# Four-sample transformer stack with two attentions, three feed-forwards and an adapter

A Trainium2 kernel in raw Bass, and a series of changes to it. Each change is traced through the code, then its result is given.

The kernel runs eight attentions (four samples, two attention layers) one after another, each as 64 units of one head and one 128-row query tile, on a common tick counter. Beside the units, a table of events places norms, projections, feed-forward steps, the expert adapter and loads at fixed ticks; each engine walks the ticks and issues its own steps in order. Queries and keys are split into bf16 parts held in `gT`, sent to DRAM and stacked back; the same `gT` later holds the feed-forward activations. PE writes scores, transposes, context sums and dense results into PSUM banks, ScalarE takes exponentials and Gelu, VectorE takes maxima, norms and residuals, and Pool prepares masks and residual terms. Counting semaphores order steps between engines, and VectorE also waits on its own counts where it reads what it wrote.

## The kernel

This version passes the check below. Parts that the changes do not touch are left out, as marked.

~~~python
from contextlib import ExitStack
import concourse.bass as bass
from concourse import mybir
P = 128
B, S, D, F = 4, 512, 256, 1024
H, DH = 16, 16
NT = S // P
ND = D // P
NF = F // P
A = 64
E16, E8 = 16, 8
GH = 4
HH = H // 2
UNITS = H * NT
QUADS = UNITS // GH
BATCH = 4 * GH
BATCHES = UNITS // BATCH
PT_RING = 8
ROW_RING = 32
BIAS_RING = 6
NEG = -1e30
PARTS_Q = 5
PARTS_K = 3
STACK = [(0, 2, 0, 0), (2, 3, 1, 0), (5, 3, 2, 0)]
ALU = mybir.AluOpType
ACT = mybir.ActivationFunctionType
AX_X = mybir.AxisListType.X
# ... lines 28 to 31 left out
TWO_PI = 6.283185307179586
PI_HI = 6.28125
PI_MID = round((TWO_PI - PI_HI) * 2 ** 23) / 2 ** 23
PI_LO = TWO_PI - PI_HI - PI_MID
PI_LIMIT = 3.1415925
ROUND = 12582912.0
RSQRT_MAGIC = 1597463007.0
ATTENTIONS = [(0, 0), (1, 0), (2, 0), (0, 1), (3, 0), (1, 1), (2, 1), (3, 1)]
ATT = {sl: a for a, sl in enumerate(ATTENTIONS)}
ALL_UNITS = UNITS * len(ATTENTIONS)
BIASED = {a: n for n, a in enumerate(a for a, (_, l) in enumerate(ATTENTIONS) if l == 1)}
TURN_LAG = 2
ACT_LAG = 3
BIAS_AT = 3
VEC_LAG = 3
SUM_AT = 17
VALUES_AT = 8
SPREAD_AT = 21
SPREAD_COPY_AT = 22
NORM_AT = 23
EVENTS = []
SLOTS = 4
RSQRT_STEPS = 4 + 3 * 3
def at(tick, engine, step, *args):
    EVENTS.append((tick, engine, step, args))
def plan_norm(t, s, k):
    for i in range(2):
        at(t + i, "v", "stats", s, k, i)
    for i in range(RSQRT_STEPS):
        at(t + 2 + i // SLOTS, f"v{i % SLOTS}", "rsqrt", s, k, i)
    for i in range(2):
        if k in (3, 4, 5):
            at(t + 3 + i, "v", "apply", s, k, i)
            at(t + 5 + i, "v", "apply_late", s, k, i)
        else:
            at(t + 5, "v", "apply", s, k, i)
    if k == 1:
        at(t + 6, "p", "res_l0", s)
    if k == 6:
        at(t + 6, "p", "res_l3", s)
def plan_turn(t, s, k):
    at(t, "pe", "turn_tokens", s, k)
    at(t + 1, "v", "feature_half", s, k)
    at(t + 1, "a", "feature_half", s, k)
def plan_qkv(t, s, l):
    for c in range(2):
        for i in (2 * c, 2 * c + 1):
            u = t + 6 * c
            at(u + i % 2, "pe", "qk", s, l, i)
            at(u + 1, "a", "hi", s, l, i)
            at(u + 2, "v", "rest", s, l, i)
            at(u + 3, "a", "mid", s, l, i)
            at(u + 4, "v", "lo", s, l, i)
            at(u + 4, "sp", "parts", s, l, i)
    at(t + 2, "pe", "v", s, l, 0)
    at(t + 3, "v", "v", s, l, 0)
    at(t + 4, "pe", "v", s, l, 1)
    at(t + 5, "v", "v", s, l, 1)
def plan_ffn(t, s, f):
    for j, (dt, da) in enumerate(zip((0, 0, 1, 3, 4, 5, 7, 8), (1, 1, 1, 5, 5, 5, 8, 8))):
        at(t + dt, "pe", "hidden", s, f, j)
        at(t + da, "a", "gelu", s, f, j)
    for i in range(NT):
        at(t + 9 + i, "pe", "ff_out", s, f, i)
    at(t + 11, "v", "ff_add", s, f, 0)
    at(t + 13, "v", "ff_add", s, f, 1)
def plan_out(t, s, l):
    for i in range(2):
        at(t + i, "pe", "project", s, l, i)
        at(t + i + 1, "v", "residual", s, l, i)
def qkv0(t, s):
    plan_turn(t, s, 0)
    plan_qkv(t + 3, s, 0)
def block0(t, s):
    plan_turn(t, s, 1)
    plan_ffn(t + 3, s, 0)
    t += 17
    at(t, "pe", "turn_expert", s)
    plan_turn(t, s, 2)
    at(t + 1, "v", "expert", s)
    at(t + 3, "pe", "down", s)
    at(t + 3, "a", "down", s)
    at(t + 5, "pe", "expert", s)
    at(t + 5, "a", "expert", s)
    at(t + 6, "pe", "up", s)
    at(t + 6, "v", "up_add", s, 0)
    at(t + 7, "v", "up_add", s, 1)
def block2(t, s):
    plan_turn(t, s, 3)
    at(t + 1, "p", "res_l2", s)
    plan_ffn(t + 3, s, 1)
def qkv3(t, s):
    plan_turn(t, s, 4)
    plan_qkv(t + 3, s, 1)
def block3(t, s):
    plan_turn(t, s, 5)
    plan_ffn(t + 3, s, 2)
    at(t + 17, "a", "store", s)
def norm(k):
    return lambda t, s: plan_norm(t, s, k)
STACKS_AT = [(-6, 5)] + [(-28, 4)] * 2 + [(-7, 4)] + [(-28, 4)] * 3 + [(-7, 4)]
BESIDE = [
    [(0, norm(0), 1), (6, qkv0, 1), (24, norm(0), 2)],
    [(11, qkv0, 2), (12, norm(1), 0), (23, block0, 0), (48, norm(3), 0), (55, block2, 0), (72, norm(4), 0)],
    [(21, block0, 1), (15, norm(1), 1), (22, norm(5), 0), (46, qkv3, 0), (47, norm(3), 1), (58, block2, 1),
     (54, norm(0), 3), (76, norm(4), 1)],
    [(15, qkv0, 3), (19, norm(1), 2), (27, block0, 2), (28, norm(5), 1), (52, norm(3), 2)],
    [(11, qkv3, 1), (12, norm(6), 0), (23, block2, 2), (40, block3, 0), (41, norm(4), 2), (48, norm(5), 2)],
    [(11, qkv3, 2), (12, norm(1), 3), (23, block0, 3), (48, norm(3), 3)],
    [(11, block2, 3), (12, norm(6), 1), (28, block3, 1), (29, norm(4), 3), (36, norm(5), 3), (45, qkv3, 3)],
    [(9, norm(6), 2), (15, block3, 2)],
    [(9, norm(6), 3), (15, block3, 3)],
]
OUTPUT_AT = [None, 8, 8, 12, 8, 8, 8, 8, 8]
for _a, (_s, _l) in enumerate(ATTENTIONS):
    for _c, _t in enumerate(STACKS_AT[_a]):
        at(UNITS * _a + _t, "a" if _a + _c == 0 else "sp", "stack", _s, _l, _c)
plan_norm(-20, 0, 0)
at(-14, "v", "setup_scale")
qkv0(-14, 0)
at(10, "v", "setup_angles")
at(10, "a", "setup_sin")
at(20, "v", "setup_silu")
at(21, "pe", "setup")
at(22, "v", "setup_weights")
for _a, _stages in enumerate(BESIDE):
    if _a:
        plan_out(UNITS * _a + OUTPUT_AT[_a], *ATTENTIONS[_a - 1])
    for _t, _plan, _s in _stages:
        _plan(UNITS * _a + _t, _s)
def last_tick(engine, step, *args):
    return max(t for t, e, st, a in EVENTS if e == engine and st == step and a[:len(args)] == args)
def first_tick(engine, step, *args):
    return min(t for t, e, st, a in EVENTS if e == engine and st == step and a[:len(args)] == args)
def plan_loads():
    ffns = sorted((first_tick("pe", "hidden", s, f), s, f) for s in range(B) for f in range(3))
    for n, (_, s, f) in enumerate(ffns):
        if n:
            _, s0, f0 = ffns[n - 1]
            at(last_tick("pe", "hidden", s0, f0) + 1, "sp", "w1", s, f)
            at(last_tick("pe", "ff_out", s0, f0) + 1, "sp", "w2", s, f)
        else:
            at(0, "sp", "w1", s, f)
# ... lines 175 to 178 left out
    for s in range(1, B):
        at(last_tick("a", "expert", s - 1) + 1, "sp", "expert", s)
        at(last_tick("a", "feature_half", s - 1, 4) + 1, "sp", "rows", s)
plan_loads()
LAST = max(e[0] for e in EVENTS)
FIRST = min(e[0] for e in EVENTS)
def dense_steps(engine):
    steps = {}
    for t, e, step, args in EVENTS:
        if e == engine:
            steps.setdefault(t, []).append((step, args))
    return steps
def order(engine, step, key):
    found = sorted(((t, n, key(args)) for n, (t, e, st, args) in enumerate(EVENTS) if e == engine and st == step),
                   key=lambda x: x[:2])
    out = {}
    for _, _, k in found:
        out.setdefault(k, len(out))
    return out
TURN = order("pe", "turn_tokens", lambda a: a)
NTH = {(s, k): sum(1 for x in TURN if x[1] == k and TURN[x] < n) for (s, k), n in TURN.items()}
FFN = order("pe", "hidden", lambda a: a[:2])
QKV = order("pe", "qk", lambda a: a[:2])
OUTP = order("pe", "project", lambda a: a[:2])
QKV_BEFORE = {sf: sum(1 for t, e, st, a in EVENTS if e == "pe" and st == "qk" and a[2] == 0 and t < t0)
              for t0, sf in sorted((t, a[:2]) for t, e, st, a in EVENTS if e == "pe" and st == "hidden" and a[2] == 0)}
ADAPT = order("pe", "down", lambda a: a[0])
assert QKV == ATT and OUTP == ATT and all(ADAPT[s] == s for s in range(B))
_gelus = {t for t, e, st, a in EVENTS if st == "gelu"}
ON_ACT = [U % 2 == 1 and not {U + ACT_LAG - 1, U + ACT_LAG - 2} & _gelus for U in range(ALL_UNITS)]
COPIES_A = [sum(ON_ACT[:U]) for U in range(ALL_UNITS + 1)]
LOADS_A = 12
LOADS_B = 9 + 2 * 4 + 6 + 3 + 4 + 1
EXPERT_LOADS = 3
ROW_LOADS = 5
BIAS_PAIRS = UNITS // 2 * len(BIASED)
def build(nc, T, out):
    with ExitStack() as ctx:
        def sb(name, shape, dt=F32):
            return ctx.enter_context(nc.sbuf_tensor(name, shape, dt))
        def sem(name):
            return ctx.enter_context(nc.semaphore(name))
# ... lines 221 to 230 left out
        b2 = [sb(f"b2_{l}", [P, D]) for l in range(2)]
        b1 = [sb(f"b1_{l}", [P, NF]) for l in range(3)]
        norm_w = [sb(f"norm_w{l}", [P, 4]) for l in range(3)]
        w1 = sb("w1", [P, ND, F])
        w2 = sb("w2", [P, NF, D])
        down_t = sb("down_t", [P, ND, A])
        up_t = sb("up_t", [A + 1, D])
# ... lines 238 to 253 left out
        pT = sb("pT", [P, PT_RING, NT, P])
        gT = sb("gT", [P, NF, S])
        bias = sb("bias", [P, BIAS_RING, 2, S])
        prob = sb("prob", [P, 3, S])
        mrow = sb("mrow", [P, ROW_RING])
        rsum = sb("rsum", [P, ROW_RING])
        rinv = sb("rinv", [P, BATCH])
        rwide = sb("rwide", [P, 2, P])
        negmask = sb("negmask", [P, NT, S], BF16)
        maskraw = sb("maskraw", [P, 2, S], U8)
        spread = sb("spread", [P, 2 * P])
        ctxn = sb("ctxn", [P, ND, S])
        parts = [gT[:, 0:3, :].rearrange("p n t -> p (n t)").bitcast(BF16)[:, 3 * S * i:3 * S * (i + 1)]
                 .rearrange("p (n t) -> p n t", t=S) for i in range(2)]
        rest = [gT[:, 6 + i, :] for i in range(2)]
        aT = gT[0:A, 0, :]
        eT = sb("eT", [A + 1, S])
        stats = sb("stats", [P, NT, 6])
        mv = sb("mv", [P, NT, 2])
        rstd = sb("rstd", [P, NT])
        nwt = sb("nwt", [P, 3, NT])
        scratch = bias[:].rearrange("p r h k -> p (r h) k")
        w_ada = scratch[:, 0:2, :]
        b_ada = scratch[0:B, 2, :]
        ada4 = scratch[0:B, 3, :]
        down_raw = scratch[0:A, 4, 0:D]
# ... lines 280 to 283 left out
        q_dram = nc.dram_tensor("q_parts", (H, PARTS_Q, DH, S), BF16).ap()
        k_dram = nc.dram_tensor("k_parts", (H, PARTS_K, DH, S), BF16).ap()
        ada_dram = nc.dram_tensor("ada_rows", (B, 2 * D), F32).ap()
        bank = [ctx.enter_context(nc.psum_tensor(f"bank{i}", [P, S], F32)) for i in range(8)]
# ... lines 288 to 344 left out
        def unit(U):
            a, u = divmod(U, UNITS)
            l = ATTENTIONS[a][1]
            c, t, e, j = u // (2 * NT * GH), u // (2 * GH) % NT, u // GH % 2, u % GH
            return a, l, c, t, e, j, HH * c + 2 * j + e, (t + 1) * P if l == 0 else S
        def bias_pair(U):
            return (BIASED[U // UNITS] * UNITS + U % UNITS) // 2
        def prob_of(U):
            _, l, _, _, _, _, _, n = unit(U)
            return prob[:, U % 3, 0:n] if l == 0 else bias[:, bias_pair(U) % BIAS_RING, U % 2, :]
        def res_count(s, layer):
            name, n = {0: ("res_l0", 2), 2: ("res_l2", 1), 3: ("res_l3", 1)}[layer]
            total = 0
            for _, _, step, args in sorted((t, i, st, a) for i, (t, e, st, a) in enumerate(EVENTS)
                                           if e == "p" and st.startswith("res")):
                total += NT * (2 if step == "res_l0" else 1)
                if step == name and args[0] == s:
                    return total
        def load_bias(eng, n):
            a = [x for x in BIASED if BIASED[x] == n // (UNITS // 2)][0]
            _, _, _, t, _, _, hd, _ = unit(UNITS * a + n % (UNITS // 2) * 2)
            src = T["fside_Bx16xSxS_0"][ATTENTIONS[a][0], hd:hd + 3:2, t * P:(t + 1) * P, :]
            eng.dma_start(bias[:, n % BIAS_RING, :, :], src.rearrange("h p k -> p h k")).then_inc(bias_in[n % BIAS_RING], 16)
        def stack(eng, s, l, c):
            a, hs = ATT[s, l], slice(c * HH, (c + 1) * HH)
            eng.wait_ge(parts_out[2 * c], 16 * PARTS_Q * (a + 1))
            eng.wait_ge(parts_out[2 * c + 1], 16 * PARTS_K * (a + 1))
            if a:
                eng.wait_ge(s_psum, UNITS * (a - 1) + UNITS // 2 * (c + 1))
            for r, k, q0, k0 in STACK:
                rows = slice(r * DH, (r + k) * DH)
# ... lines 376 to 380 left out
        def _(sp):
# ... lines 382 to 393 left out
            for s in range(1, B):
                sp.dma_start(xy[s][:], T["x"][s].rearrange("(t p) d -> p t d", p=P)).then_inc(x_in[s], 16)
            def ffn_source(s, f, part):
                if f == 1:
                    e8 = sp.value_load(idx[0:1, B + s:B + s + 1], min_val=0, max_val=E8 - 1)
                    return T["L2_cond_Wi" if part == 1 else "L2_cond_Wo"][bass.ds(e8, 1)].rearrange("a d f -> (a d) f")
                return T[f"L{0 if f == 0 else 3}_cond_W{part}"]
            def load_w1(s, f):
                n = FFN[s, f]
                if n:
                    sp.wait_ge(f1_psum, NF * n)
                sp.dma_start(w1[:], ffn_source(s, f, 1).rearrange("(c p) n -> p c n", p=P)).then_inc(w1_in, 16)
            def load_w2(s, f):
                n = FFN[s, f]
                if n:
                    sp.wait_ge(f2_psum, 2 * n)
                sp.dma_start(w2[:], ffn_source(s, f, 2).rearrange("(c p) n -> p c n", p=P)).then_inc(w2_in, 16)
            def parts_to_dram(s, l, i):
                a, c, is_k = ATT[s, l], i // 2, i % 2
                hs = slice(c * HH, (c + 1) * HH)
                if a:
                    sp.wait_ge(stack_in[c], 96 * a)
                sp.wait_ge(lo_done, 4 * a + i + 1)
                dram, n = (k_dram, PARTS_K) if is_k else (q_dram, PARTS_Q)
                for j in range(n):
                    sp.dma_start(dram[hs, j].rearrange("h d t -> h (d t)"),
                                 parts[i % 2][:, j % 3, :]).then_inc(parts_out[i], 16)
            def bias_first():
                sp.wait_ge(setup_v, SETUP_V)
                for n in range(BIAS_RING):
                    load_bias(sp, n)
            def expert(s):
                if s:
                    sp.wait_ge(ad_act, 2 * s)
                e16 = sp.value_load(idx[0:1, s:s + 1], min_val=0, max_val=E16 - 1)
                sp.dma_start(exp_w[:], T["L1_cond_expert_W"][bass.ds(e16, 1)].rearrange("a o i -> (a o) i")).then_inc(expert_in, 16)
                sp.dma_start(exp_b[:, 0:1], T["L1_cond_expert_b"][bass.ds(e16, 1)].rearrange("a o -> o a")).then_inc(expert_in, 16)
                sp.dma_start(exp_b[:, 1:2], T["L1_cond_domain_emb"][bass.ds(e16, 1)].rearrange("a o -> o a")).then_inc(expert_in, 16)
            def rows(s):
                if s:
                    sp.wait_ge(hT_a, TURN[s - 1, 4] + 1)
                    sp.wait_ge(hT_v, TURN[s - 1, 4] + 1)
                else:
                    sp.wait_ge(ada_out, 16)
                e8 = sp.value_load(idx[0:1, B + s:B + s + 1], min_val=0, max_val=E8 - 1)
                sp.dma_start(b1[1][:], T["L2_cond_bi"][bass.ds(e8, 1)].rearrange("a (j p) -> p (a j)", p=P)).then_inc(rows_in, 16)
                for j, name in enumerate(["L2_cond_bo", "L2_cond_gamma", "L2_cond_beta"]):
                    sp.dma_start(l2row[:, j, :], T[name][bass.ds(e8, 1)].rearrange("a d -> (a d)").partition_broadcast(P)).then_inc(rows_in, 16)
                sp.dma_start(ada[:], ada_dram[s].partition_broadcast(P)).then_inc(rows_in, 16)
            steps = dense_steps("sp")
            do = {"parts": parts_to_dram, "stack": lambda s, l, c: stack(sp, s, l, c), "w1": load_w1, "w2": load_w2,
                  "expert": expert, "rows": rows, "bias_first": bias_first}
            sp.wait_ge(load_a, 16 * LOADS_A)
            for U in range(FIRST, LAST + 1):
                V = U - BIAS_AT
# ... lines 449 to 454 left out
        def _(pool):
            n_const = [0]
            def const(ins):
                n_const[0] += 1
                ins.then_inc(consts, 1)
                pool.wait_ge(consts, n_const[0])
# ... lines 461 to 464 left out
            def late(dst, src):
                pool.dma_start(dst, src).then_inc(load_b, 16)
# ... lines 467 to 505 left out
            pool.wait_ge(setup_p, 1)
            pool.tensor_scalar(wq[1][:], wq[1][:], 0.25, None, ALU.mult).then_inc(setup_p, 1)
            pool.wait_ge(setup_p, 2)
            pool.tensor_scalar(bqk[1][:, 0:4:2], bqk[1][:, 0:4:2], 0.25, None, ALU.mult).then_inc(setup_p, 1)
            pool.wait_ge(setup_p, 3)
            pool.wait_ge(setup_v, SETUP_ADA)
            pool.dma_start(ada_dram, ada4).then_inc(ada_out, 16)
            pooled = [0]
            def res(ins):
                pooled[0] += 1
                ins.then_inc(res_pool, 1)
            def res_landed():
                pool.wait_ge(res_pool, pooled[0])
            def res_l0(s):
                pool.wait_ge(tok[1], NT * NTH[s, 1] + NT)
                for t in range(NT):
                    res(pool.tensor_tensor(x1[:, t, :], x1[:, t, :], xy[s][:, t, :], ALU.subtract))
                res_landed()
                for t in range(NT):
                    res(pool.tensor_tensor(x1[:, t, :], x1[:, t, :], b2[0][:], ALU.add))
                res_landed()
            def res_l2(s):
                pool.wait_ge(rows_in, 16 * ROW_LOADS * (s + 1))
                pool.wait_ge(t_psum, TURN[s, 3] + 1)
                for t in range(NT):
                    res(pool.tensor_tensor(xy[s][:, t, :], xy[s][:, t, :], l2row[:, 0, :], ALU.add))
                res_landed()
            def res_l3(s):
                pool.wait_ge(tok[5], NT * NTH[s, 5] + NT)
                for t in range(NT):
                    res(pool.tensor_tensor(xy[s][:, t, :], xy[s][:, t, :], b2[1][:], ALU.add))
                res_landed()
            def mask_load(m):
                pool.dma_start(maskraw[:, m % 2, :],
                               T["mask_Bx1xSxS_bk0"][m // NT, 0, m % NT * P:(m % NT + 1) * P, :]).then_inc(mask_in[m % 2], 16)
            def mask_term(m):
                pool.wait_ge(mask_in[m % 2], 16 * (m // 2 + 1))
                for keys in (slice(0, PIECE), slice(PIECE, S)):
                    pool.tensor_scalar(negmask[:, m % NT, keys], maskraw[:, m % 2, keys], NEG, None, ALU.mult).then_inc(mask_neg, 1)
                pool.wait_ge(mask_neg, 2 * (m + 1))
                if m + 2 < NT * B:
                    mask_load(m + 2)
            def mask_pair(n, t):
                pool.wait_ge(bias_in[n % BIAS_RING], 16 * (n // BIAS_RING + 1))
                for i in range(PIECES):
                    keys = slice(i % 2 * PIECE, (i % 2 + 1) * PIECE)
                    b_n = bias[:, n % BIAS_RING, i // 2, keys]
                    pool.tensor_tensor(b_n, b_n, negmask[:, t, keys], ALU.add).then_inc(masked, 1)
                pool.wait_ge(masked, PIECES * (n + 1))
# ... lines 555 to 557 left out
            for U in range(FIRST, LAST + 1):
                V = U + MASK_AHEAD
# ... lines 560 to 567 left out
        def _(act):
            def exponentials(U):
                a, l, c, t, e, j, hd, n = unit(U)
                act.wait_ge(max_done, U + 1)
                if l == 0:
                    if U >= 3:
                        act.wait_ge(pt_psum, U - 2)
                    act.activation(prob_of(U), score_bank[U % 2][:, 0:n], ACT.Exp, bias=mrow[:, U % ROW_RING:U % ROW_RING + 1],
                                   accum_out=rsum[:, U % ROW_RING:U % ROW_RING + 1]).then_inc(p_done, 1)
                else:
                    act.activation(prob_of(U), prob_of(U), ACT.Exp, scale=-1.0, bias=mrow[:, U % ROW_RING:U % ROW_RING + 1],
                                   accum_out=rsum[:, U % ROW_RING:U % ROW_RING + 1]).then_inc(p_done, 1)
            def copy(U):
                a, l, c, t, e, j, hd, n = unit(U)
                act.wait_ge(pt_psum, U + 1)
                if U >= PT_RING:
                    act.wait_ge(ctx_psum, (U - PT_RING) // GH + 1)
                act.activation(pT[:, U % PT_RING, 0:n // P, :],
                               turn_bank[U % 2][:, 0:n].rearrange("p (k q) -> p k q", q=P),
                               ACT.Identity).then_inc(pt_a, 1)
            def spread_copy(p):
                act.wait_ge(spread_psum, p + 1)
                if p:
                    act.wait_ge(ctx_norm, p)
                act.activation(spread[:], ctx_bank[:, 2 * P:4 * P], ACT.Identity).then_inc(spread_done, 1)
            def feature_half(s, k):
                act.wait_ge(t_psum, TURN[s, k] + 1)
                w = {0: 0, 1: 1, 5: 2}.get(k)
                if w is None:
                    act.activation(hT[:, 0, :], dense_bank[0][:], ACT.Identity).then_inc(hT_a, 1)
                else:
                    act.activation(hT[:, 0, :], dense_bank[0][:], ACT.Identity, scale=norm_w[w][:, 0:1],
                                   bias=norm_w[w][:, 2:3]).then_inc(hT_a, 1)
            def hi(s, l, i):
                a = ATT[s, l]
                act.wait_ge(qk_psum, 4 * a + i + 1)
                n = PARTS_K if i % 2 else PARTS_Q
                if i >= 2:
                    act.wait_ge(parts_out[i - 2], 16 * n * (a + 1))
                elif a:
                    act.wait_ge(parts_out[i + 2], 16 * n * a)
                act.activation(parts[i % 2][:, 0, :], dense_bank[QK_BANK[i]][:], ACT.Identity,
                               bias=bqk[l][:, i:i + 1]).then_inc(hi_done, 1)
            def mid(s, l, i):
                act.wait_ge(rest_done, 4 * ATT[s, l] + i + 1)
                act.activation(parts[i % 2][:, 1, :], rest[i % 2], ACT.Identity).then_inc(mid_done, 1)
            def gelu(s, f, j):
                n = FFN[s, f]
                if j == 0:
                    for i in (2, 3):
                        act.wait_ge(parts_out[i], 16 * (PARTS_K if i % 2 else PARTS_Q) * QKV_BEFORE[s, f])
                if f == 1 and j == 0:
                    act.wait_ge(rows_in, 16 * ROW_LOADS * (s + 1))
                act.wait_ge(f1_psum, NF * n + j + 1)
                act.activation(gT[:, j, :], dense_bank[FF_BANK[j]][:], ACT.Gelu_apprx_sigmoid if f == 2 else ACT.Gelu,
                               bias=b1[f][:, j:j + 1]).then_inc(g_done, 1)
            def down(s):
                act.wait_ge(ad_psum, 5 * ADAPT[s] + 2)
                act.activation(aT, dense_bank[0][0:A, :], ACT.Gelu, bias=down_b[:]).then_inc(ad_act, 1)
            def expert(s):
                act.wait_ge(ad_psum, 5 * ADAPT[s] + 3)
                act.wait_ge(ad_wt, 2 * ADAPT[s] + 2)
                act.activation(eT[0:A, :], dense_bank[1][0:A, :], ACT.Identity, bias=exp_b[:, 2:3]).then_inc(ad_act, 1)
            def store(s):
                act.wait_ge(ff_done, 2 * FFN[s, 2] + 2)
                act.dma_start(out[s].rearrange("(t p) d -> p t d", p=P), xy[s][:]).then_inc(stored, 16)
            def setup_sin():
                act.wait_ge(setup_v, SETUP_ANGLES)
                act.activation(sin_t[:, 14:16, :], sin_t[:, 12:14, :], ACT.Sin).then_inc(setup_a, 1)
                act.wait_ge(setup_a, 1)
                act.activation(sin_t[:, 16:18, :], sin_t[:, 14:16, :], ACT.Exp, scale=-1.0).then_inc(setup_a, 1)
            steps = dense_steps("a")
            do = {"feature_half": feature_half, "stack": lambda s, l, c: stack(act, s, l, c), "hi": hi, "mid": mid, "gelu": gelu, "down": down, "expert": expert,
                  "store": store, "setup_sin": setup_sin}
            act.wait_ge(load_a, 16 * LOADS_A)
            act.wait_ge(setup_v, SETUP_SCALE)
            for U in range(FIRST, max(LAST + 1, ALL_UNITS + NORM_AT)):
                V = U - ACT_LAG
# ... lines 646 to 649 left out
                V = U - SPREAD_COPY_AT
# ... lines 651 to 659 left out
        def _(v):
            n_setup = [0]
            def step(ins):
                n_setup[0] += 1
                ins.then_inc(setup_v, 1)
                v.wait_ge(setup_v, n_setup[0])
            count = [0]
            def link(ins):
                count[0] += 1
                ins.then_inc(vec, 1)
                v.wait_ge(vec, count[0])
            r = lambda i: sin_t[:, i, :]
            def setup_scale():
                v.wait_ge(load_a, 16 * LOADS_A)
                step(v.tensor_scalar(wq[0][:], wq[0][:], 0.25, None, ALU.mult))
                step(v.tensor_scalar(bqk[0][:, 0:4:2], bqk[0][:, 0:4:2], 0.25, None, ALU.mult))
                assert n_setup[0] == SETUP_SCALE
# ... lines 677 to 695 left out
            def setup_silu():
                v.wait_ge(setup_a, 2)
                step(v.tensor_scalar(sin_t[:, 18:20, :], sin_t[:, 16:18, :], 1.0, None, ALU.add))
                step(v.reciprocal(sin_t[:, 20:22, :], sin_t[:, 18:20, :]))
                step(v.tensor_tensor(sin_t[:, 22:24, :], sin_t[:, 20:22, :], sin_t[:, 14:16, :], ALU.mult))
                assert n_setup[0] == SETUP_SILU
            def setup_weights():
                v.wait_ge(setup_t, 3)
                step(v.tensor_tensor(ada4, dense_bank[0][0:B, :], b_ada, ALU.add))
                step(v.tensor_scalar(ada4[:, 0:D], ada4[:, 0:D], 1.0, None, ALU.add))
                assert n_setup[0] == SETUP_ADA
                step(v.tensor_copy(down_t[:], dense_bank[1][:, 0:ND * A].rearrange("p (c a) -> p c a", a=A)))
                step(v.tensor_copy(up_t[0:A, :], dense_bank[2][0:A, 0:D]))
                assert n_setup[0] == SETUP_V
            def state(s, k):
                return x1 if k == 1 else xy[s]
            def stats_of(s, k, i):
                if k == 0:
                    v.wait_ge(x_in[s], 16)
                for t in (2 * i, 2 * i + 1):
                    count[0] += 1
                    v.bn_stats(stats[:, t, :], state(s, k)[:, t, :]).then_inc(vec, 1)
            chain = [0]
            def rsqrt(s, k, i):
                var, bits, guess, sq = nwt[:, 0, :], nwt[:, 1, :], rstd[:], nwt[:, 2, :]
                v.wait_ge(vec, chain[0] if i else count[0])
                if i == 0:
                    for t in range(NT):
# ... lines 724 to 743 left out
            def norm_rows(k):
                return {3: (ln1[:, 0, :], ln1[:, 1, :]), 4: (l2row[:, 1, :], l2row[:, 2, :]),
                        5: (ada[:, 0:D], ada[:, D:2 * D])}[k]
            def apply(s, k, i):
                v.wait_ge(vec, chain[0])
                if k in (0, 1, 6):
                    for t in (2 * i, 2 * i + 1):
                        v.tensor_scalar(h[:, t, :], state(s, k)[:, t, :], mv[:, t, 0:1], rstd[:, t:t + 1],
                                        ALU.subtract, ALU.mult).then_inc(tok[min(k, 5)], 1)
                else:
                    y = xy[s]
                    if k == 4:
                        v.wait_ge(rows_in, 16 * ROW_LOADS * (s + 1))
                    for t in (2 * i, 2 * i + 1):
                        count[0] += 1
                        v.scalar_tensor_tensor(out=y[:, t, :], in0=y[:, t, :], scalar=mv[:, t, 0:1], in1=norm_rows(k)[0],
                                               op0=ALU.subtract, op1=ALU.mult).then_inc(vec, 1)
            def apply_late(s, k, i):
                y = xy[s]
                v.wait_ge(vec, count[0])
                for t in (2 * i, 2 * i + 1):
                    ins = v.scalar_tensor_tensor(out=y[:, t, :], in0=y[:, t, :], scalar=rstd[:, t:t + 1],
                                                 in1=norm_rows(k)[1], op0=ALU.mult, op1=ALU.add)
                    if k == 4:
                        count[0] += 1
                        ins.then_inc(vec, 1)
                    else:
                        ins.then_inc(tok[3 if k == 3 else 4], 1)
                if k == 4:
                    v.wait_ge(vec, count[0])
            def feature_half(s, k):
                v.wait_ge(t_psum, TURN[s, k] + 1)
                w = {0: 0, 1: 1, 5: 2}.get(k)
                if w is None:
                    v.tensor_copy(hT[:, 1, :], dense_bank[1][:]).then_inc(hT_v, 1)
                else:
                    v.tensor_scalar(hT[:, 1, :], dense_bank[1][:], norm_w[w][:, 1:2], norm_w[w][:, 3:4],
                                    ALU.mult, ALU.add).then_inc(hT_v, 1)
            def rest_of(s, l, i):
                v.wait_ge(hi_done, 4 * ATT[s, l] + i + 1)
                v.scalar_tensor_tensor(out=rest[i % 2], in0=dense_bank[QK_BANK[i]][:], scalar=bqk[l][:, i:i + 1],
                                       in1=parts[i % 2][:, 0, :], op0=ALU.add, op1=ALU.subtract).then_inc(rest_done, 1)
            def lo(s, l, i):
                v.wait_ge(mid_done, 4 * ATT[s, l] + i + 1)
                v.tensor_tensor(parts[i % 2][:, 2, :], rest[i % 2], parts[i % 2][:, 1, :],
                                ALU.subtract).then_inc(lo_done, 1)
            def values_out(s, l, i):
                a = ATT[s, l]
                if a < 2:
                    v.wait_ge(consts, CONSTS)
                v.wait_ge(v_psum, 2 * a + i + 1)
                for t in (2 * i, 2 * i + 1):
                    v.tensor_tensor(va[a % 2][:, t, :, 0:3:2, :],
                                    dense_bank[V_BANK[i]][:, (t % 2) * D:(t % 2 + 1) * D].rearrange("p (h e d) -> p h e d", e=2, d=DH),
                                    bv[l][:].rearrange("p (h e d) -> p h e d", e=2, d=DH), ALU.add).then_inc(v_done, 1)
            def pairs(psum):
                return psum[:].rearrange("p (t d) -> p t d", d=D)
            def residual(s, l, i):
                v.wait_ge(wo_psum, 2 * ATT[s, l] + i + 1)
                tt = slice(2 * i, 2 * i + 2)
                dst = xy[s] if l else x1
                link(v.tensor_tensor(dst[:, tt, :], pairs(dense_bank[i]), xy[s][:, tt, :], ALU.add))
                v.tensor_tensor(dst[:, tt, :], dst[:, tt, :], bo[l][:].unsqueeze(1).broadcast_to([P, 2, D]),
                                ALU.add).then_inc(wo_done, 1)
                v.wait_ge(wo_done, 2 * ATT[s, l] + i + 1)
            def ff_add(s, f, i):
                n, tt = FFN[s, f], slice(2 * i, 2 * i + 2)
                if i == 0:
# ... lines 812 to 817 left out
                if f == 0:
                    for t in (2 * i, 2 * i + 1):
                        v.scalar_tensor_tensor(out=xy[s][:, t, :], in0=x1[:, t, :], scalar=gate[:, s:s + 1],
                                               in1=xy[s][:, t, :], op0=ALU.mult, op1=ALU.add).then_inc(tok[2], 1)
                        v.wait_ge(tok[2], NT * NTH[s, 2] + t + 1)
            def expert(s):
                v.wait_ge(ad_psum, 5 * ADAPT[s] + 1)
                v.tensor_copy(exp_wt[:], dense_bank[2][0:A, 0:A]).then_inc(ad_wt, 1)
                v.wait_ge(expert_in, 16 * EXPERT_LOADS * (s + 1))
                v.tensor_tensor(exp_b[:, 2:3], exp_b[:, 0:1], exp_b[:, 1:2], ALU.add).then_inc(ad_wt, 1)
            def up_add(s, i):
                v.wait_ge(ad_psum, 5 * ADAPT[s] + 4 + i)
                tt = slice(2 * i, 2 * i + 2)
                v.tensor_tensor(xy[s][:, tt, :], pairs(dense_bank[UP_BANK[i]]), xy[s][:, tt, :], ALU.add).then_inc(up_done, 1)
                v.wait_ge(up_done, 2 * ADAPT[s] + i + 1)
            def maxima(U):
                a, l, c, t, e, j, hd, n = unit(U)
                m = mrow[:, U % ROW_RING:U % ROW_RING + 1]
                if l == 0:
                    v.wait_ge(s_psum, U + 1)
                    v.tensor_reduce(m, score_bank[U % 2][:, 0:n], AX_X, ALU.max, negate=True).then_inc(max_done, 1)
                else:
                    if j % 2 == 0:
                        v.wait_ge(masked, PIECES * (bias_pair(U) + 1))
                    v.wait_ge(s_psum, U + 1)
                    v.tensor_tensor_reduce(out=prob_of(U), in0=score_bank[U % 2][:], in1=prob_of(U), scale=-1.0,
                                           scalar=3e38, op0=ALU.add, op1=ALU.min, accum_out=m).then_inc(max_done, 1)
            def copy(U):
                a, l, c, t, e, j, hd, n = unit(U)
                v.wait_ge(pt_psum, U + 1)
                if U >= PT_RING:
                    v.wait_ge(ctx_psum, (U - PT_RING) // GH + 1)
                v.tensor_copy(pT[:, U % PT_RING, 0:n // P, :],
                              turn_bank[U % 2][:, 0:n].rearrange("p (k q) -> p k q", q=P)).then_inc(pt_v, 1)
# ... lines 852 to 860 left out
            def normalize(p):
                a, b = divmod(p, BATCHES)
                c, t = b // 2, b % 2 * 2
                if b == 0 and a:
                    v.wait_ge(wo_psum, 2 * a)
                v.wait_ge(spread_done, p + 1)
                v.tensor_tensor(ctxn[:, c, t * P:(t + 2) * P], ctx_bank[:, 0:2 * P], spread[:], ALU.mult).then_inc(ctx_norm, 1)
# ... lines 868 to 873 left out
            def slot(i, U):
                for name, args in small[i].get(U, []):
                    do[name](*args)
            for U in range(FIRST, max(LAST + 1, ALL_UNITS + NORM_AT + 1)):
                slot(0, U)
                V = U - VEC_LAG
# ... lines 880 to 885 left out
                V = U - SUM_AT
                if 0 <= V < ALL_UNITS and V % BATCH == 0:
                    invert(V // BATCH)
                V = U - NORM_AT
# ... lines 890 to 897 left out
        def _(pe):
            def dense_banks_free(upto):
                if upto["qkv"]:
                    pe.wait_ge(v_done, 4 * upto["qkv"])
                    pe.wait_ge(rest_done, 4 * upto["qkv"])
                if upto["ffn"]:
                    pe.wait_ge(ff_done, 2 * upto["ffn"])
# ... lines 905 to 921 left out
            def hT_ready(s, k):
                pe.wait_ge(hT_a, TURN[s, k] + 1)
                pe.wait_ge(hT_v, TURN[s, k] + 1)
            def qk(s, l, i):
# ... lines 926 to 934 left out
                if i == 3:
                    pe.wait_ge(rest_done, 4 * ATT[s, l] + 1)
                w, c0 = (wk[l] if i % 2 else wq[l]), (i // 2) * P
                for c in range(ND):
# ... lines 939 to 942 left out
            def v_rows(s, l, i):
                if i:
                    pe.wait_ge(rest_done, 4 * ATT[s, l] + 2)
                for t in (2 * i, 2 * i + 1):
                    for c in range(ND):
                        mm = pe.matmul(dense_bank[V_BANK[i]][:, (t % 2) * D:(t % 2 + 1) * D], hT[:, c, t * P:(t + 1) * P],
                                       wv[l][:, c, :], start=c == 0, stop=c == ND - 1)
                mm.then_inc(v_psum, 1)
# ... lines 951 to 960 left out
                    issued["out"] += 1
            def hidden(s, f, j):
                n = FFN[s, f]
                if j == 0:
                    hT_ready(s, (1, 3, 5)[f])
                    pe.wait_ge(w1_in, 16 * (n + 1))
                if j >= 3:
                    pe.wait_ge(g_done, NF * n + j - 2)
                for c in range(ND):
                    mm = pe.matmul(dense_bank[FF_BANK[j]][:], w1[:, c, j * P:(j + 1) * P], hT[:, c, :],
                                   start=c == 0, stop=c == ND - 1)
                mm.then_inc(f1_psum, 1)
            def ff_out(s, f, t):
                n = FFN[s, f]
                if t == 0:
                    pe.wait_ge(w2_in, 16 * (n + 1))
                for j in range(NF):
                    if t == 0 and j in (0, 6, 7):
                        pe.wait_ge(g_done, NF * n + max(6, j + 1))
                    mm = pe.matmul(dense_bank[FF_OUT_BANK[t // 2]][:, (t % 2) * D:(t % 2 + 1) * D],
                                   gT[:, j, t * P:(t + 1) * P], w2[:, j, :], start=j == 0, stop=j == NF - 1)
                if t % 2:
                    mm.then_inc(f2_psum, 1)
                if t == NT - 1:
                    issued["ffn"] += 1
            def turn_expert(s):
                pe.wait_ge(expert_in, 16 * EXPERT_LOADS * (s + 1))
                pe.wait_ge(ff_done, 2 * FFN[s, 0] + 2)
                pe.transpose(dense_bank[2][0:A, 0:A], exp_w[:], ident[0:A, 0:A]).then_inc(ad_psum, 1)
            def down(s):
                hT_ready(s, 2)
                if not ADAPT[s]:
                    pe.wait_ge(setup_v, SETUP_V)
                for c in range(ND):
                    mm = pe.matmul(dense_bank[0][0:A, :], down_t[:, c, :], hT[:, c, :], start=c == 0, stop=c == ND - 1)
                mm.then_inc(ad_psum, 1)
            def expert(s):
                pe.wait_ge(ad_act, 2 * ADAPT[s] + 1)
                pe.wait_ge(ad_wt, 2 * ADAPT[s] + 1)
                pe.matmul(dense_bank[1][0:A, :], exp_wt[:], aT, start=True, stop=True).then_inc(ad_psum, 1)
            def up(s):
                pe.wait_ge(ad_act, 2 * ADAPT[s] + 2)
                for t in range(NT):
                    mm = pe.matmul(dense_bank[UP_BANK[t // 2]][:, (t % 2) * D:(t % 2 + 1) * D], eT[:, t * P:(t + 1) * P],
                                   up_t[:], start=True, stop=True)
                    if t % 2:
                        mm.then_inc(ad_psum, 1)
                issued["up"] += 1
# ... lines 1009 to 1021 left out
            def scores(U):
# ... lines 1023 to 1025 left out
                if U >= 2:
                    pe.wait_ge(p_done if unit(U - 2)[1] == 0 else max_done, U - 1)
                mm = pe.matmul(score_bank[U % 2][:, 0:n], qs[:, hd, t * P:(t + 1) * P], ks[:, hd, 0:n],
                               start=True, stop=l == 1)
# ... lines 1030 to 1032 left out
            def copied(U):
                pe.wait_ge(pt_v, U - COPIES_A[U])
                if COPIES_A[U]:
                    pe.wait_ge(pt_a, COPIES_A[U])
# ... lines 1037 to 1044 left out
            def values(w):
# ... lines 1046 to 1049 left out
                if GH * w % BATCH == 0 and w:
                    pe.wait_ge(ctx_norm, GH * w // BATCH)
                for k in range(n // P):
                    for j in range(GH):
# ... lines 1054 to 1058 left out
            def spread_sums(p):
                pe.wait_ge(inv_done, p + 1)
                if p:
                    pe.wait_ge(spread_done, p)
                for w in range(2):
                    mm = pe.transpose(ctx_bank[:, (2 + w) * P:(3 + w) * P], rwide[:, w, :], ident[:])
                mm.then_inc(spread_psum, 1)
# ... lines 1066 to 1069 left out
            for U in range(FIRST, max(LAST + 1, ALL_UNITS + NORM_AT + 1)):
# ... lines 1071 to 1074 left out
                V = U - TURN_LAG
                if 0 <= V < ALL_UNITS:
                    turn(V)
                V = U - VALUES_AT
                if 0 <= V < ALL_UNITS and V % GH == 0:
                    values(V // GH)
                V = U - SPREAD_AT
# ... lines 1082 to 1085 left out
QK_BANK = (2, 0, 1, 2)
V_BANK = (1, 0)
FF_BANK = (2, 0, 1, 2, 0, 1, 2, 0)
FF_OUT_BANK = (1, 2)
UP_BANK = (2, 0)
MASK_AHEAD = 4
PIECES = 4
PIECE = S // 2
CONST_IDENT = 2
CONSTS = CONST_IDENT + 7
SETUP_SCALE = 2
SETUP_ANGLES = SETUP_SCALE + 5 + 2 + 2 * 8
SETUP_SILU = SETUP_ANGLES + 3
SETUP_ADA = SETUP_SILU + 2
SETUP_V = SETUP_ADA + 2
_NAMES = ["x", "condB_gatescore", "itok_B_0_15", "itok_B_0_7", "itok_B_34_63", "fside_Bx16xSxS_0", "mask_Bx1xSxS_bk0"]
# ... lines 1102 to 1105 left out
def kernel(**inputs):
# ... lines 1107 to 1115 left out
    T = {n: nc.dram_tensor("in_" + n, a.shape, mybir.dt.from_np(a.dtype), kind="ExternalInput").ap()
         for n, a in arrays.items()}
    out = nc.dram_tensor("out_0", (B, S, D), F32, kind="ExternalOutput").ap()
# ... lines 1119 to 1122 left out
~~~

## The check

Each version is built for the chip and then run in the instruction-level simulator with its race detector on. The run must end, and the outputs must be finite and agree with the reference within bounds. A version can fail by a data race (a PSUM bank conflict among them), a semaphore race, a deadlock, NaN or inf, wrong values, a read of memory that it has not written, or a refusal by the build. The simulator fills memory that was never written with NaN and refuses most reads of bytes that still belong to an earlier tile.

## Change 1, to the kernel above

~~~diff
--- before.py
+++ after.py
@@ -88,13 +88,13 @@
     at(t + 4, "pe", "v", s, l, 1)
     at(t + 5, "v", "v", s, l, 1)
 def plan_ffn(t, s, f):
-    for j, (dt, da) in enumerate(zip((0, 0, 1, 3, 4, 5, 7, 8), (1, 1, 1, 5, 5, 5, 8, 8))):
+    for j, (dt, da) in enumerate(zip((0, 1, 2, 4, 5, 6, 8, 9), (3, 3, 3, 7, 7, 7, 10, 10))):
         at(t + dt, "pe", "hidden", s, f, j)
         at(t + da, "a", "gelu", s, f, j)
-    for i in range(NT):
-        at(t + 9 + i, "pe", "ff_out", s, f, i)
-    at(t + 11, "v", "ff_add", s, f, 0)
-    at(t + 13, "v", "ff_add", s, f, 1)
+    for i in range(2 * NT):
+        at(t + 11 + i, "pe", "ff_out", s, f, i // 2, i % 2)
+    at(t + 15, "v", "ff_add", s, f, 0)
+    at(t + 19, "v", "ff_add", s, f, 1)
 def plan_out(t, s, l):
     for i in range(2):
         at(t + i, "pe", "project", s, l, i)
@@ -105,7 +105,7 @@
 def block0(t, s):
     plan_turn(t, s, 1)
     plan_ffn(t + 3, s, 0)
-    t += 17
+    t += 23
     at(t, "pe", "turn_expert", s)
     plan_turn(t, s, 2)
     at(t + 1, "v", "expert", s)
@@ -970,18 +970,19 @@
                     mm = pe.matmul(dense_bank[FF_BANK[j]][:], w1[:, c, j * P:(j + 1) * P], hT[:, c, :],
                                    start=c == 0, stop=c == ND - 1)
                 mm.then_inc(f1_psum, 1)
-            def ff_out(s, f, t):
+            def ff_out(s, f, t, part):
                 n = FFN[s, f]
-                if t == 0:
+                if t == 0 and part == 0:
                     pe.wait_ge(w2_in, 16 * (n + 1))
-                for j in range(NF):
-                    if t == 0 and j in (0, 6, 7):
-                        pe.wait_ge(g_done, NF * n + max(6, j + 1))
+                    pe.wait_ge(g_done, NF * n + 6)
+                for j in range(NF // 2 * part, NF // 2 * (part + 1)):
+                    if t == 0 and j in (6, 7):
+                        pe.wait_ge(g_done, NF * n + j + 1)
                     mm = pe.matmul(dense_bank[FF_OUT_BANK[t // 2]][:, (t % 2) * D:(t % 2 + 1) * D],
                                    gT[:, j, t * P:(t + 1) * P], w2[:, j, :], start=j == 0, stop=j == NF - 1)
-                if t % 2:
+                if part and t % 2:
                     mm.then_inc(f2_psum, 1)
-                if t == NT - 1:
+                if part and t == NT - 1:
                     issued["ffn"] += 1
             def turn_expert(s):
                 pe.wait_ge(expert_in, 16 * EXPERT_LOADS * (s + 1))
~~~

The change spreads the hidden and gelu steps over more ticks, splits each ff_out accumulation into two half-length steps, and starts the expert part of block0 six ticks later. Two things are to be checked: whether every norm, project and store at a fixed tick still follows the ff_add or up_add it relies on, and whether each split accumulation keeps its FF_OUT_BANK columns undisturbed until ff_add reads them.

`(23, block0, 0)` stands in attention 1, so `t += 23` bases its expert part at tick 46 and the two `up_add` steps land at 52 and 53. `(48, norm(3), 0)` has not moved: for k = 3 `plan_norm` puts `stats` at 48 and 49, `apply` at 51 and 52, `apply_late` at 53 and 54.

VectorE thus runs `apply(0, 3, 1)` at 52, rewriting tiles 2 and 3 of `xy[0]` and incrementing `vec`. At 53 `up_add(0, 1)` reads those tiles. Its wait is `v.wait_ge(ad_psum, 5 * ADAPT[s] + 4 + i)`, a PE count, and the `vec` wait of `apply_late` is planned behind it in that tick. The Trainium skill's VectorE page says program order alone does not make a same-engine read-after-write safe. The norm has also run before the adapter's sum was added.

Within this block the halves run tile by tile, ticks 37 to 44. For `(55, block2, 0)` they run from 69 to 76, while `project` stands at 72 and 73 and `residual` reads the second one's result from `dense_bank[1]`, which `ff_add` reads at 73. That second fault lies about twenty ticks later.

Verdict: it fails with a data race.

Result: the version failed with a data race.

~~~text
RaceCondition: Single-core race (core 0)
READ(xy0) without proper synchronization with prior op WRITE(xy0) which is DVE instruction #401, but this READ is only synchronized with DVE instructions through #400.
Prior Instruction I-5327 : DVE TensorScalarPtr wait:S[vec]>=110 out=[dt.float32@xy0_set+512:[[1024, 128], [1, 256]]] in=[dt.float32@xy0_set+512:[[1024, 128], [1, 256]], dt.float32@mv_set+4:[[8, 128], [1, 1]], dt.float32@ln1_set:[[512, 128], [1, 256]]] op0=AluOpType.subtract reverse0=False op1=AluOpType.mult reverse1=False apply_transpose=False is_tensor_scalar_addr=False is_scalar_tensor_tensor=True is_tensor_tensor_scan=False negate_second_output=False  update:S[vec]++1
[cut]
~~~

## Change 2, to the kernel above

~~~diff
--- before.py
+++ after.py
@@ -204,8 +204,30 @@
               for t0, sf in sorted((t, a[:2]) for t, e, st, a in EVENTS if e == "pe" and st == "hidden" and a[2] == 0)}
 ADAPT = order("pe", "down", lambda a: a[0])
 assert QKV == ATT and OUTP == ATT and all(ADAPT[s] == s for s in range(B))
-_gelus = {t for t, e, st, a in EVENTS if st == "gelu"}
-ON_ACT = [U % 2 == 1 and not {U + ACT_LAG - 1, U + ACT_LAG - 2} & _gelus for U in range(ALL_UNITS)]
+V_LOAD = {"stats": 8, "rsqrt": 2, "apply": 9, "apply_late": 9, "feature_half": 7, "rest": 8, "lo": 8, "v": 8, "residual": 14,
+          "ff_add": 12, "expert": 3, "up_add": 7}
+A_LOAD = {"feature_half": 7, "hi": 7, "mid": 7, "gelu": 10, "down": 20, "expert": 6}
+def copy_sides():
+    load = {}
+    for t, e, step, _ in EVENTS:
+        kind = "v" if e[0] == "v" else e
+        cost = {"v": V_LOAD, "a": A_LOAD}.get(kind, {}).get(step, 0)
+        load[kind, t] = load.get((kind, t), 0) + cost
+    sides, v, a = [], 0.0, 0.0
+    for U in range(ALL_UNITS):
+        t = U + VEC_LAG
+        n = 4 if ATTENTIONS[min(t, ALL_UNITS - 1) // UNITS][1] else (min(t, ALL_UNITS - 1) // (2 * GH) % NT + 1)
+        biased = ATTENTIONS[min(t, ALL_UNITS - 1) // UNITS][1]
+        v = 0.75 * v + (8 if biased else 1 + 1.4 * n) + sum(load.get(("v", t + d), 0) for d in (-1, 0)) / 2
+        a = 0.75 * a + (9 if biased else 4 + 1.3 * n) + sum(load.get(("a", t + d), 0) for d in (-1, 0)) / 2
+        side = a < v
+        if side:
+            a += 0.5 + 1.4 * n
+        else:
+            v += 0.8 + 1.5 * n
+        sides.append(side)
+    return sides
+ON_ACT = copy_sides()
 COPIES_A = [sum(ON_ACT[:U]) for U in range(ALL_UNITS + 1)]
 LOADS_A = 12
 LOADS_B = 9 + 2 * 4 + 6 + 3 + 4 + 1
@@ -263,8 +285,8 @@
         maskraw = sb("maskraw", [P, 2, S], U8)
         spread = sb("spread", [P, 2 * P])
         ctxn = sb("ctxn", [P, ND, S])
-        parts = [gT[:, 0:3, :].rearrange("p n t -> p (n t)").bitcast(BF16)[:, 3 * S * i:3 * S * (i + 1)]
-                 .rearrange("p (n t) -> p n t", t=S) for i in range(2)]
+        parts = [gT[:, 0:6, :].rearrange("p n t -> p (n t)").bitcast(BF16)[:, 3 * S * i:3 * S * (i + 1)]
+                 .rearrange("p (n t) -> p n t", t=S) for i in range(4)]
         rest = [gT[:, 6 + i, :] for i in range(2)]
         aT = gT[0:A, 0, :]
         eT = sb("eT", [A + 1, S])
@@ -601,20 +623,17 @@
             def hi(s, l, i):
                 a = ATT[s, l]
                 act.wait_ge(qk_psum, 4 * a + i + 1)
-                n = PARTS_K if i % 2 else PARTS_Q
-                if i >= 2:
-                    act.wait_ge(parts_out[i - 2], 16 * n * (a + 1))
-                elif a:
-                    act.wait_ge(parts_out[i + 2], 16 * n * a)
-                act.activation(parts[i % 2][:, 0, :], dense_bank[QK_BANK[i]][:], ACT.Identity,
+                if a:
+                    act.wait_ge(parts_out[i], 16 * (PARTS_K if i % 2 else PARTS_Q) * a)
+                act.activation(parts[i][:, 0, :], dense_bank[QK_BANK[i]][:], ACT.Identity,
                                bias=bqk[l][:, i:i + 1]).then_inc(hi_done, 1)
             def mid(s, l, i):
                 act.wait_ge(rest_done, 4 * ATT[s, l] + i + 1)
-                act.activation(parts[i % 2][:, 1, :], rest[i % 2], ACT.Identity).then_inc(mid_done, 1)
+                act.activation(parts[i][:, 1, :], rest[i % 2], ACT.Identity).then_inc(mid_done, 1)
             def gelu(s, f, j):
                 n = FFN[s, f]
                 if j == 0:
-                    for i in (2, 3):
+                    for i in range(4):
                         act.wait_ge(parts_out[i], 16 * (PARTS_K if i % 2 else PARTS_Q) * QKV_BEFORE[s, f])
                 if f == 1 and j == 0:
                     act.wait_ge(rows_in, 16 * ROW_LOADS * (s + 1))
@@ -782,10 +801,10 @@
             def rest_of(s, l, i):
                 v.wait_ge(hi_done, 4 * ATT[s, l] + i + 1)
                 v.scalar_tensor_tensor(out=rest[i % 2], in0=dense_bank[QK_BANK[i]][:], scalar=bqk[l][:, i:i + 1],
-                                       in1=parts[i % 2][:, 0, :], op0=ALU.add, op1=ALU.subtract).then_inc(rest_done, 1)
+                                       in1=parts[i][:, 0, :], op0=ALU.add, op1=ALU.subtract).then_inc(rest_done, 1)
             def lo(s, l, i):
                 v.wait_ge(mid_done, 4 * ATT[s, l] + i + 1)
-                v.tensor_tensor(parts[i % 2][:, 2, :], rest[i % 2], parts[i % 2][:, 1, :],
+                v.tensor_tensor(parts[i][:, 2, :], rest[i % 2], parts[i][:, 1, :],
                                 ALU.subtract).then_inc(lo_done, 1)
             def values_out(s, l, i):
                 a = ATT[s, l]
~~~

The change widens parts to four slots in gT, has hi wait only for the previous attention's transfer, and assigns pT copies to engines by estimated load. Two things are to be checked: whether the waits on pt_v and pt_a hold for any sequence that copy_sides returns, and whether parts_to_dram sends, for every i, the slot of parts that hi, mid and lo wrote.

`copy_sides` returns one boolean per unit, and `COPIES_A` is its running sum. `copied` waits `pe.wait_ge(pt_v, U - COPIES_A[U])` and `pe.wait_ge(pt_a, COPIES_A[U])`. For any sequence the two thresholds add up to U and divide the units before U by side, so that place holds.

`hi`, `mid`, `rest_of` and `lo` now use `parts[i]`, while `parts_to_dram` still sends `parts[i % 2][:, j % 3, :]`. Piece 2 of attention 0 is therefore built in slot 2 and sent from slot 0: five transfers from tick -1 on, counted on `parts_out[2]`, with j = 0 and j = 3 reading `parts[0][:, 0, :]`.

`(6, qkv0, 1)` puts `hi(1, 0, 0)` at tick 10. It writes `parts[0][:, 0, :]` with a = 1, after waiting `qk_psum` for 5 and `parts_out[0]` for 16 * 5 * 1 = 80. Those 80 count piece 0 only. The `stack` that waits `parts_out[2]` runs on SP at tick 5 and does not hold ScalarE. Nothing keeps the write behind the transfers. The second fault, heads 8 to 15 receiving query parts of heads 0 to 7, shows only when outputs are compared.

Verdict: it fails with a data race.

Result: the version failed with a data race.

~~~text
RaceCondition: Single-core race (core 0)
WRITE(gT) without proper synchronization with prior op READ(gT) that updates parts_out2 to 64, but this WRITE only waited on parts_out2 >= 0. The prior op is SDMA packets on HWDGE queue of SP (qSPDynamicHW) engines 0,1,2,3,4,5,6,7 (#27 on engine 0).
Prior Instruction I-83 :  SP DMACopy out=[dt.bfloat16@q_parts_set+352256:[[40960, 8], [512, 16], [1, 512]]] in=[dt.bfloat16@gT_set:[[8192, 128], [1, 1], [1, 512]]] queue=qSPDynamicHW mode=Copy oob_is_err=True cce_op=AluOpType.bypass single_packet=False ant_dge_precooked=False  update:S[parts_out2]+=16
[cut]
~~~

## Change 3, to the kernel above

~~~diff
--- before.py
+++ after.py
@@ -263,8 +263,8 @@
         maskraw = sb("maskraw", [P, 2, S], U8)
         spread = sb("spread", [P, 2 * P])
         ctxn = sb("ctxn", [P, ND, S])
-        parts = [gT[:, 0:3, :].rearrange("p n t -> p (n t)").bitcast(BF16)[:, 3 * S * i:3 * S * (i + 1)]
-                 .rearrange("p (n t) -> p n t", t=S) for i in range(2)]
+        parts = [gT[:, 0:6, :].rearrange("p n t -> p (n t)").bitcast(BF16)[:, 3 * S * i:3 * S * (i + 1)]
+                 .rearrange("p (n t) -> p n t", t=S) for i in range(4)]
         rest = [gT[:, 6 + i, :] for i in range(2)]
         aT = gT[0:A, 0, :]
         eT = sb("eT", [A + 1, S])
@@ -417,7 +417,7 @@
                 dram, n = (k_dram, PARTS_K) if is_k else (q_dram, PARTS_Q)
                 for j in range(n):
                     sp.dma_start(dram[hs, j].rearrange("h d t -> h (d t)"),
-                                 parts[i % 2][:, j % 3, :]).then_inc(parts_out[i], 16)
+                                 parts[i][:, j % 3, :]).then_inc(parts_out[i], 16)
             def bias_first():
                 sp.wait_ge(setup_v, SETUP_V)
                 for n in range(BIAS_RING):
@@ -601,20 +601,17 @@
             def hi(s, l, i):
                 a = ATT[s, l]
                 act.wait_ge(qk_psum, 4 * a + i + 1)
-                n = PARTS_K if i % 2 else PARTS_Q
-                if i >= 2:
-                    act.wait_ge(parts_out[i - 2], 16 * n * (a + 1))
-                elif a:
-                    act.wait_ge(parts_out[i + 2], 16 * n * a)
-                act.activation(parts[i % 2][:, 0, :], dense_bank[QK_BANK[i]][:], ACT.Identity,
+                if a:
+                    act.wait_ge(parts_out[i], 16 * (PARTS_K if i % 2 else PARTS_Q) * a)
+                act.activation(parts[i][:, 0, :], dense_bank[QK_BANK[i]][:], ACT.Identity,
                                bias=bqk[l][:, i:i + 1]).then_inc(hi_done, 1)
             def mid(s, l, i):
                 act.wait_ge(rest_done, 4 * ATT[s, l] + i + 1)
-                act.activation(parts[i % 2][:, 1, :], rest[i % 2], ACT.Identity).then_inc(mid_done, 1)
+                act.activation(parts[i][:, 1, :], rest[i % 2], ACT.Identity).then_inc(mid_done, 1)
             def gelu(s, f, j):
                 n = FFN[s, f]
                 if j == 0:
-                    for i in (2, 3):
+                    for i in range(4):
                         act.wait_ge(parts_out[i], 16 * (PARTS_K if i % 2 else PARTS_Q) * QKV_BEFORE[s, f])
                 if f == 1 and j == 0:
                     act.wait_ge(rows_in, 16 * ROW_LOADS * (s + 1))
@@ -782,10 +779,10 @@
             def rest_of(s, l, i):
                 v.wait_ge(hi_done, 4 * ATT[s, l] + i + 1)
                 v.scalar_tensor_tensor(out=rest[i % 2], in0=dense_bank[QK_BANK[i]][:], scalar=bqk[l][:, i:i + 1],
-                                       in1=parts[i % 2][:, 0, :], op0=ALU.add, op1=ALU.subtract).then_inc(rest_done, 1)
+                                       in1=parts[i][:, 0, :], op0=ALU.add, op1=ALU.subtract).then_inc(rest_done, 1)
             def lo(s, l, i):
                 v.wait_ge(mid_done, 4 * ATT[s, l] + i + 1)
-                v.tensor_tensor(parts[i % 2][:, 2, :], rest[i % 2], parts[i % 2][:, 1, :],
+                v.tensor_tensor(parts[i][:, 2, :], rest[i % 2], parts[i][:, 1, :],
                                 ALU.subtract).then_inc(lo_done, 1)
             def values_out(s, l, i):
                 a = ATT[s, l]
~~~

The change gives each of the four query and key pieces its own slot of parts in gT, and alters the parts_out waits in hi and gelu accordingly. Two things are to be checked: whether hi writes gT rows 0 to 5 only after earlier ff_out reads and transfers of them have ended, and whether rest, still two slots, is read by mid and lo before rest_of refills it.

Four slots of 1536 bf16 elements fill rows 0 to 5 of `gT`; `rest` keeps rows 6 and 7. `hi` waits `parts_out[i]` for 16 * 5 * a or 16 * 3 * a, the full count of every earlier transfer of slot i. It also waits `qk_psum` for 4 * a + i + 1. The Trainium skill's TensorE page states that matmuls complete in program order, so every `ff_out` issued before that `qk` has finished reading. No `qk` stands between a `gelu` and its `ff_out`: in attention 2, `ff_out` ends at 36 and `qk` starts at 49. In the other direction `gelu` waits on all four `parts_out` counts, so all four slots are sent before rows 0 to 7 are filled.

`rest[i % 2]` is refilled by `rest_of(i + 2)`, which waits `hi_done` for that piece. ScalarE is a strict FIFO and issues `mid(i)` at u + 3, well before `hi(i + 2)` at u + 7, so `mid` has read. `lo(i)` at u + 4 itself waits `mid_done` for piece i; before `hi(i + 2)` at u + 7 ScalarE has waited `max_done` of a later `maxima` (in the first qkv, `parts_out` in `stack`), which covers `lo(i)`, so the `hi_done` wait of `rest_of(i + 2)` at u + 8 covers it too. Both readers finish before the refill.

Verdict: it passes the check.

Result: the version passed the check.

## Change 4, on top of change 3

~~~diff
--- before.py
+++ after.py
@@ -129,20 +129,19 @@
     at(t + 17, "a", "store", s)
 def norm(k):
     return lambda t, s: plan_norm(t, s, k)
-STACKS_AT = [(-6, 5)] + [(-28, 4)] * 2 + [(-7, 4)] + [(-28, 4)] * 3 + [(-7, 4)]
+STACKS_AT = [(-6, 5)] + [(-28, 4)] * 2 + [(-20, 4)] + [(-28, 4)] * 3 + [(-20, 4)]
 BESIDE = [
     [(0, norm(0), 1), (6, qkv0, 1), (24, norm(0), 2)],
-    [(11, qkv0, 2), (12, norm(1), 0), (23, block0, 0), (48, norm(3), 0), (55, block2, 0), (72, norm(4), 0)],
-    [(21, block0, 1), (15, norm(1), 1), (22, norm(5), 0), (46, qkv3, 0), (47, norm(3), 1), (58, block2, 1),
-     (54, norm(0), 3), (76, norm(4), 1)],
-    [(15, qkv0, 3), (19, norm(1), 2), (27, block0, 2), (28, norm(5), 1), (52, norm(3), 2)],
+    [(11, qkv0, 2), (12, norm(1), 0), (23, block0, 0), (48, norm(3), 0), (55, block2, 0)],
+    [(8, norm(4), 0), (15, norm(5), 0), (22, norm(1), 1), (23, qkv3, 0), (35, block0, 1), (42, norm(0), 3), (60, norm(3), 1)],
+    [(3, block2, 1), (20, norm(4), 1), (23, qkv0, 3), (27, norm(1), 2), (34, norm(5), 1), (36, block0, 2), (61, norm(3), 2)],
     [(11, qkv3, 1), (12, norm(6), 0), (23, block2, 2), (40, block3, 0), (41, norm(4), 2), (48, norm(5), 2)],
-    [(11, qkv3, 2), (12, norm(1), 3), (23, block0, 3), (48, norm(3), 3)],
-    [(11, block2, 3), (12, norm(6), 1), (28, block3, 1), (29, norm(4), 3), (36, norm(5), 3), (45, qkv3, 3)],
+    [(11, qkv3, 2), (12, norm(1), 3), (23, block0, 3), (48, norm(3), 3), (55, block2, 3)],
+    [(9, norm(4), 3), (16, norm(5), 3), (23, norm(6), 1), (24, qkv3, 3), (36, block3, 1)],
     [(9, norm(6), 2), (15, block3, 2)],
     [(9, norm(6), 3), (15, block3, 3)],
 ]
-OUTPUT_AT = [None, 8, 8, 12, 8, 8, 8, 8, 8]
+OUTPUT_AT = [None, 8, 8, 20, 8, 8, 8, 8, 8]
 for _a, (_s, _l) in enumerate(ATTENTIONS):
     for _c, _t in enumerate(STACKS_AT[_a]):
         at(UNITS * _a + _t, "a" if _a + _c == 0 else "sp", "stack", _s, _l, _c)
@@ -204,8 +203,30 @@
               for t0, sf in sorted((t, a[:2]) for t, e, st, a in EVENTS if e == "pe" and st == "hidden" and a[2] == 0)}
 ADAPT = order("pe", "down", lambda a: a[0])
 assert QKV == ATT and OUTP == ATT and all(ADAPT[s] == s for s in range(B))
-_gelus = {t for t, e, st, a in EVENTS if st == "gelu"}
-ON_ACT = [U % 2 == 1 and not {U + ACT_LAG - 1, U + ACT_LAG - 2} & _gelus for U in range(ALL_UNITS)]
+V_LOAD = {"stats": 8, "rsqrt": 2, "apply": 9, "apply_late": 9, "feature_half": 7, "rest": 8, "lo": 8, "v": 8, "residual": 14,
+          "ff_add": 12, "expert": 3, "up_add": 7}
+A_LOAD = {"feature_half": 7, "hi": 7, "mid": 7, "gelu": 10, "down": 20, "expert": 6}
+def copy_sides():
+    load = {}
+    for t, e, step, _ in EVENTS:
+        kind = "v" if e[0] == "v" else e
+        cost = {"v": V_LOAD, "a": A_LOAD}.get(kind, {}).get(step, 0)
+        load[kind, t] = load.get((kind, t), 0) + cost
+    sides, v, a = [], 0.0, 0.0
+    for U in range(ALL_UNITS):
+        t = U + VEC_LAG
+        n = 4 if ATTENTIONS[min(t, ALL_UNITS - 1) // UNITS][1] else (min(t, ALL_UNITS - 1) // (2 * GH) % NT + 1)
+        biased = ATTENTIONS[min(t, ALL_UNITS - 1) // UNITS][1]
+        v = 0.75 * v + (8 if biased else 1 + 1.4 * n) + sum(load.get(("v", t + d), 0) for d in (-1, 0)) / 2
+        a = 0.75 * a + (9 if biased else 4 + 1.3 * n) + sum(load.get(("a", t + d), 0) for d in (-1, 0)) / 2
+        side = a < v
+        if side:
+            a += 0.5 + 1.4 * n
+        else:
+            v += 0.8 + 1.5 * n
+        sides.append(side)
+    return sides
+ON_ACT = copy_sides()
 COPIES_A = [sum(ON_ACT[:U]) for U in range(ALL_UNITS + 1)]
 LOADS_A = 12
 LOADS_B = 9 + 2 * 4 + 6 + 3 + 4 + 1
~~~

The change moves several norm, qkv3, block and stack steps to other ticks, sets OUTPUT_AT[3] to 20, and chooses the engine of each pT copy with copy_sides. Two things are to be checked: whether project at tick 20 falls after block2's use of the dense banks and before normalize waits on wo_psum, and whether h, hT and x1 are each consumed before the moved steps overwrite them.

`(3, block2, 1)` in attention 3 puts `hidden` at 6 to 14, `ff_out` at 15 to 18 and `ff_add` at 17 and 19; `project` stands at 20 and 21. `issued["ffn"] += 1` runs at 18, so from there `dense_banks_free` turns the count into a `ff_done` wait that includes this feed-forward. With `NORM_AT = 23`, `normalize(11)` falls at tick 7 and `normalize(12)` at 23. The latter waits `wo_psum` for 6, reached by the `project` at 21, so `ctxn` is complete before and intact after.

`h` is filled in attention 2 at 27 and 47 and in attention 3 at 32; its turns stand at 35, at 23 of attention 3, and at 36. Each VectorE `feature_half` waits `t_psum` one tick after its turn, ahead of the next fill. `hT` turns in attention 3 stand at 3, 23, 36 and 53, with last readers at 14, 33, 47 and 56; matmuls complete in order, so `t_psum` follows them. `x1` of sample 1 is last read by `ff_add` at 51 of attention 2, and `residual` rewrites it at 21 of attention 3.

Verdict: it passes the check.

Result: the version passed the check.

## Change 5, on top of change 4

~~~diff
--- before.py
+++ after.py
@@ -141,7 +141,7 @@
     [(9, norm(6), 2), (15, block3, 2)],
     [(9, norm(6), 3), (15, block3, 3)],
 ]
-OUTPUT_AT = [None, 8, 8, 20, 8, 8, 8, 8, 8]
+OUTPUT_AT = [None, 8, 8, 12, 8, 8, 8, 8, 8]
 for _a, (_s, _l) in enumerate(ATTENTIONS):
     for _c, _t in enumerate(STACKS_AT[_a]):
         at(UNITS * _a + _t, "a" if _a + _c == 0 else "sp", "stack", _s, _l, _c)
~~~

The change moves the output projection and residual of the third attention from tick 20 to tick 12 of the following attention. Two things are to be checked: whether ctxn is fully normalized for that attention when project reads it, and whether project and residual use dense_bank[0] and dense_bank[1] at ticks when block2's hidden, gelu and ff_out steps neither hold nor overwrite live data there.

`normalize(11)` is the fourth batch of the third attention. With `NORM_AT = 23` it falls at 176 + 23 = 199, tick 7 of attention 3, ahead of `project` at 12. The next writer of `ctxn`, `normalize(12)`, waits `wo_psum` for 6, which only this `project` completes. `ctxn` holds.

`(3, block2, 1)` starts `plan_ffn` at 6, so `hidden` runs at 6, 6, 7, 9, 10, 11, 13, 14. `FF_BANK` sends j = 4 to `dense_bank[0]` at 10; ScalarE's `gelu` for it stands at 11. PE's last wait on that work is in `hidden` j = 5, `NF * n + j - 2` = 27 with n = 3, which covers j = 0 to 2. At 12 `project` writes `dense_bank[0]`, the bank `residual(2, 0, 0)` then reads. `issued["ffn"]` counts this feed-forward only at 18, so a `ff_done` wait cannot cover it.

PE may write the bank while `gelu` j = 4 reads it; the Trainium skill's PSUM page says the hardware does not arbitrate and the read can return wrong data. `hidden` j = 7 at 14 also rewrites `dense_bank[0]` with no wait of its own on `residual` at 13, a later second fault.

Verdict: it fails with a data race.

Result: the version failed with a data race.

~~~text
PsumBankConflict: PSUM bank conflict (core 0): PE WRITE(bank5) and the earlier Activation READ(bank5) both use PSUM bank 5, partitions 0-31, and nothing orders them: the earlier instruction is Activation instruction #394 and engine PE is only synchronized with Activation instructions through #391. Two engines may not access one 2048-byte PSUM bank within the same 32-partition quadrant at the same time, reads included and whether or not their bytes overlap (here partitions 0-127 on Activation and 0-127 on PE): the bank is one single-ported RAM per partition and the hardware does not arbitrate. On trn2 the NEFF runs to completion and NRT reports TRAINIUM_NC_ERROR_TYPE_PSUM_COLLISION (NRT_EXEC_COMPLETED_WITH_ERR, code 1004), a colliding read can return corrupted data and a colliding Activation or DVE write is mostly dropped; measured for every pairing of a PE write, an Activation read or write and a DVE read or write in one block, clean across quadrants and across banks. Order the two with a semaphore wait, or put them on different banks. (neuron-cc's scheduler fences such pairs, in a pass concourse does not run; Tile serializes the accesses to each PSUM bank.)
[cut]
~~~
